# A change to a kernel

A Trainium2 kernel in raw Bass. Each change is traced through the code before it is run; then its result is given, and at the end why.

## The inputs

From the reference program:

~~~python
kernel_name = 'mk_macaron_d2_jaxref_r8_792da3'
~~~

The reference program's inputs, by name, type and shape:

~~~text
L0_attn_x: float32 [1, 2048, 128]
L0_attn_wq: float32 [128, 128]
L0_attn_wk: float32 [128, 128]
L0_attn_wv: float32 [128, 128]
L0_attn_wo: float32 [128, 128]
L0_attn_bo: float32 [128]
L0_ffn_Wr: float32 [8, 128]
L0_ffn_W1: float32 [8, 128, 512]
L0_ffn_b1: float32 [8, 512]
L0_ffn_Wo: float32 [512, 128]
L0_ffn_bo: float32 [128]
L0_ffn_gamma: float32 [128]
L0_ffn_beta: float32 [128]
L1_attn_W: float32 [384, 128]
L1_attn_b: float32 [384]
L1_ffn_W1: float32 [512, 128]
L1_ffn_b1: float32 [512]
L1_ffn_W2: float32 [128, 512]
L1_ffn_b2: float32 [128]
~~~

## The kernel

This version passes the check below. Parts that the changes do not touch are left out, as marked.

~~~python
from contextlib import ExitStack
import concourse.bass as bass
from concourse import mybir
F32 = mybir.dt.float32
BF16 = mybir.dt.bfloat16
F16 = mybir.dt.float16
I32 = mybir.dt.int32
ALU = mybir.AluOpType
ACT = mybir.ActivationFunctionType
AX = mybir.AxisListType
P = 128
T = 2048
D = 128
NB = T // P
CH = 512
NCH = T // CH
BPC = CH // P
H = 16
DH = D // H
G = 4
NG = H // G
SCALE = float(DH) ** -0.5
E = 8
HID = 512
HT = HID // P
# ... lines 26 to 31 stand in the diff
COLS = P // SLOT
MAX_ROW = TERMS * DH
MAX_PARTS = 2
MAX_UNIT = 16384.0
VW = 32
# ... lines 37 to 39 left out
    def on(self, engine):
        self.engine = engine
        return self
# ... lines 43 to 46 left out
    def wait(self):
        if self.count:
            self.engine.wait_ge(self.semaphore, self.count)
def macaron_layers(nc, x_in, wq, wk, wv, wo, bo, wr, w1, b1, wo2, bo2, gamma, beta,
# ... lines 51 to 54 left out
    def sb(name, shape, dt=F32):
        if name not in buffers:
            buffers[name] = stack.enter_context(nc.sbuf_tensor(name, shape, dt))
        return buffers[name]
    def sem(name):
        names[0] += 1
        return stack.enter_context(nc.semaphore(f"{name}_{names[0]}"))
    with stack:
        blk = stack.enter_context(nc.Block())
        psum = stack.enter_context(nc.psum_tensor("psum", [P, 8, CH], F32))
        x_res = sb("x_res", [P, NB, D])
        ident = sb("ident", [P, P])
        ident_bf = sb("ident_bf", [P, P], BF16)
        later_keys = sb("later_keys", [P, P], BF16)
        ones_mat = sb("ones_mat", [P, P])
        xn = sb("xn", [P, NB, D])
        xn_t = sb("xn_t", [P, T])
        hidden = sb("hidden", [P, 2, HT, CH])
        parts = sb("parts", [P, 8 * 2 * CH], F16)
        x_plus = sb("x_plus", [P, NB, D])
        q_slots = sb("q_slots", [P, NG, T], F16)
        k_slots = sb("k_slots", [P, H, T], F16)
# ... lines 77 to 84 left out
        qk_bias, fb1_col = bias_cols[:, 0:2], bias_cols[:, 2:2 + HT]
        wr_t = sb("wr_t", [P, E])
# ... lines 87 to 93 stand in the diff
        beta_half = sb("beta_half", [P, D])
        rank = sb("rank", [P, E])
# ... lines 96 to 104 stand in the diff
            def __init__(self, name):
                self.stats = sb(f"{name}_stats", [P, NB, 6])
                self.mean_var = sb(f"{name}_mean_var", [P, NB, 2])
                self.v = sb(f"{name}_v", [P, NB])
                self.rstd = sb(f"{name}_rstd", [P, NB])
                self.tmp = sb(f"{name}_tmp", [P, NB])
        def norm_stats(dve, own, s, src, b0, n):
            own.wait()
            for b in range(b0, b0 + n):
                own(dve.bn_stats(s.stats[:, b, :], src[:, b, :]))
            own.wait()
            for b in range(b0, b0 + n):
                own(dve.bn_aggr(s.mean_var[:, b, :], s.stats[:, b, :]))
            own.wait()
# ... lines 119 to 133 left out
        def norm_apply(dve, s, dst, src, b):
            return dve.tensor_scalar(dst[:, b, :], src[:, b, :], s.mean_var[:, b, 0:1], s.rstd[:, b:b + 1],
                                     ALU.subtract, ALU.mult)
        def bcast_blocks(tile2d, n):
            return tile2d[:, :].rearrange("p (a d) -> p a d", a=1).broadcast_to([P, n, D])
# ... lines 139 to 147 stand in the diff
                    norm_apply(dve, scratch, xn, x_res, b).then_inc(self.ready, 1)
        class Projection:
            V_BANK = 3
            def __init__(self, w_qkv, biased, norms, order):
                self.w_qkv, self.biased, self.norms, self.order = w_qkv, biased, norms, order
                self.xnt_psum, self.xnt_ready = sem("xnt_psum"), sem("xnt_ready")
                self.proj_done, self.hi_ready, self.lo_ready = sem("proj_done"), sem("hi_ready"), sem("lo_ready")
# ... lines 155 to 164 left out
            def transposes(self, pe, n):
                self.norms.wait(pe, self.order[n])
                if n >= 2:
                    pe.wait_ge(self.xnt_ready, n)
                for i in range(BPC):
                    last = pe.transpose(self.t_bank(n)[:, i * P:(i + 1) * P], xn[:, self.order[n] * BPC + i, :], ident[:, :])
                last.then_inc(self.xnt_psum, 1)
# ... lines 172 to 219 left out
        def expert_layer(first, order, given, norms, next_norms, released=None, following=None):
            s1, s2 = NormScratch("norm"), NormScratch("norm_out")
            x_parts = parts[:, 0:4 * CH].rearrange("p (n r t) -> p n r t", n=2, r=2)
            logit = sb("logit", [P, BPC, E])
            top = sb("top", [P, BPC])
            tied = sb("tied", [P, BPC, E])
            onehot = sb("onehot", [P, NB, NPART, E], BF16)
            onehot_t = sb("onehot_t", [NPART * E, 2, CH], BF16)
# ... lines 228 to 231 left out
            MASK_BANKS, DOWN_BANK, PREP_BANK = 4, 6, 7
            xnt_psum, xhi_ready, xnt_ready = sem("xnt_psum"), sem("xhi_ready"), sem("xnt_ready")
            xlo_ready = sem("xlo_ready")
            logits_done, onehot_ready = sem("logits_done"), sem("onehot_ready")
            oht_psum, oht_ready = sem("oht_psum"), sem("oht_ready")
            mask_psum, mask_ready, xmask_ready = sem("mask_psum"), sem("mask_ready"), sem("xmask_ready")
            expert_mm, experts_done = sem("expert_mm"), sem("experts_done")
            gelu_done, down_done, y_ready = sem("gelu_done"), sem("down_done"), sem("y_ready")
            pool_pre = sem("pool_pre")
            if first:
                x_loaded = [sem(f"x_loaded{n}") for n in range(2)]
                w1_loaded = [sem(f"w1_loaded{n}") for n in range(2)]
# ... lines 244 to 251 stand in the diff
                w1_in = q_slots[:, :, :].rearrange("p a t -> p (a t)").bitcast(F32).rearrange("p (e i) -> p e i", e=E)
                taken = [0]
# ... lines 254 to 264 left out
                wmax = sb("wmax", [P, 3])
                wmax_col = sb("wmax_col", [P, 1])
                wmax_row = sb("wmax_row", [1, 1])
# ... lines 268 to 270 left out
                qk_max = sb("qk_max", [P, 3])
                qk_max_row = sb("qk_max_row", [3, 1])
                qk_max_diag = sb("qk_max_diag", [3, 3])
# ... lines 274 to 281 stand in the diff
                    return bass.AP(tensor=ap.tensor, offset=ap.offset, ap=[[0, P], [1, ap.shape[0]]])
                @blk.sync
                def _(sp):
                    w1_dram = w1.rearrange("e d i -> d e i")
                    sp.dma_start(x_res[:, 0:BPC, :], x_dram[:, 0:BPC, :]).then_inc(x_loaded[0], 16)
                    sp.dma_start(w1_in[:, 0:E // 2, :], w1_dram[:, 0:E // 2, :]).then_inc(w1_loaded[0], 16)
# ... lines 288 to 291 left out
                    for dst, src in ((bo2_bc[:, :], row(bo2)),
# ... lines 293 to 297 left out
                                     (col_in[2:2 + HT, :], fb1.rearrange("(t p) -> t p", p=P)),
                                     (w_qkv0[:, 0, :], wq), (w_qkv0[:, 1, :], wk), (w_qkv0[:, 2, :], wv),
# ... lines 300 to 305 stand in the diff
                    sp.dma_start(slot_dram[0][:, TERMS, :, :],
                                 k_slots[:, 1, :]).then_inc(rest_rows_stored, 16)
                    sp.dma_start(slot_dram[1][:, TERMS, MAX_PARTS:DH, :],
# ... lines 309 to 315 stand in the diff
            def _(pe):
                def transposes(n):
                    norms.wait(pe, order[n])
                    if n >= 1:
                        pe.wait_ge(oht_ready, n)
                    for i in range(BPC):
                        last = pe.transpose(psum[:, PREP_BANK, i * P:(i + 1) * P], xn[:, order[n] * BPC + i, :], ident[:, :])
                    last.then_inc(xnt_psum, 1)
# ... lines 324 to 330 stand in the diff
                    last.then_inc(logits_done, 1)
                def choices(n):
                    pe.wait_ge(onehot_ready, n + 1)
# ... lines 334 to 361 left out
                def biases(n):
                    pe.wait_ge(oht_ready, n + 1)
# ... lines 364 to 370 stand in the diff
                    if n >= 1:
                        pe.wait_ge(y_ready, n)
# ... lines 373 to 376 left out
                    for i in range(BPC):
                        for t in range(HT):
                            last = pe.matmul(psum[:, DOWN_BANK, i * D:(i + 1) * D],
                                             hidden[:, n % 2, t, i * P:(i + 1) * P], wo2_sb[:, t, :],
                                             start=(t == 0), stop=(t == HT - 1))
                    last.then_inc(down_done, 1)
# ... lines 383 to 396 stand in the diff
                    pe.matmul(psum[:, PREP_BANK, 0:2], ones_mat[:, :], abs_sum[:, :], start=True, stop=True)
# ... lines 398 to 400 left out
                    last.then_inc(total_ready, 1)
# ... lines 402 to 413 stand in the diff
                    pe.wait_ge(oht_ready, NCH)
# ... lines 415 to 499 left out
            def _(pool):
                if first:
# ... lines 502 to 508 left out
                    pool.affine_select(out=ident_bf[:, :], in_=ident_bf[:, :], compare_op=ALU.not_equal, fill=1.0,
                                       base=0, pattern=[[-1, P]], channel_multiplier=1).then_inc(masks_done, 1)
                    pool.affine_select(out=later_keys[:, :], in_=later_keys[:, :], compare_op=ALU.is_ge, fill=NEG,
                                       base=0, pattern=[[1, P]], channel_multiplier=-1).then_inc(masks_done, 1)
                    pool.iota(rank[:, :], pattern=[[-1, E]], base=E, channel_multiplier=0,
                              allow_small_or_imprecise_dtypes=True).then_inc(masks_done, 1)
# ... lines 515 to 520 stand in the diff
                    lo, hi = order[n] * BPC, (order[n] + 1) * BPC
                    norms.wait(pool, order[n])
                    pool.tensor_tensor(x_plus[:, lo:hi, :], xn[:, lo:hi, :], bcast_blocks(bo2_bc, BPC),
                                       ALU.add).then_inc(pool_pre, 1)
                    pool.tensor_tensor(x_res[:, lo:hi, :], x_res[:, lo:hi, :], bcast_blocks(beta_half, BPC),
                                       ALU.add).then_inc(pool_pre, 1)
            @blk.vector
            def _(dve):
# ... lines 529 to 538 left out
                    def per_block(ap):
                        return ap.rearrange("p (b a) -> p b a", a=1).broadcast_to([P, BPC, E])
# ... lines 541 to 577 left out
                def scale_of_w1():
                    own(dve.memset(wmax[:, :], 0.0))
                    own.wait()
                    for half in range(2):
                        dve.wait_ge(w1_loaded[half], 16)
                        own(dve.tensor_reduce(wmax[:, half:half + 1], w1_in[:, half * E // 2:(half + 1) * E // 2, :],
                                              axis=AX.XY, op=ALU.max, apply_absolute_value=True))
# ... lines 585 to 598 stand in the diff
                                          ALU.arith_shift_right))
                    own.wait()
# ... lines 601 to 653 left out
                def qk_scales(part):
                    if part == 0:
                        own(dve.memset(qk_max[:, :], 0.0))
                        own.wait()
                        own(dve.tensor_reduce(qk_max[:, 0:1], w_qkv0[:, 0:2, :], axis=AX.XY, op=ALU.max,
                                              apply_absolute_value=True))
# ... lines 660 to 674 stand in the diff
                        own(dve.tensor_tensor(qk_scale[:, 1:2], qk_scale[:, 1:2], psum[:, PREP_BANK, P + 2:P + 3],
                                              ALU.max))
# ... lines 677 to 701 left out
                for k in range(NCH * E):
# ... lines 703 to 734 left out
                        qk_scales(0)
                    if first and n == 3 and e in (2, 4):
# ... lines 737 to 742 stand in the diff
            x_parts = parts[:, 0:4 * CH].rearrange("p (n r t) -> p n r t", n=2, r=2)
            up_done, relu_done, down_done = sem("up_done"), sem("relu_done"), sem("down_done")
            pool_pre, x_ready, stored = sem("pool_pre"), sem("x_ready"), sem("stored")
# ... lines 746 to 754 left out
                def down(n):
                    if n >= 2:
                        pe.wait_ge(x_ready, n - 1)
                    pe.wait_ge(relu_done, HT * (n + 1))
                    for i in range(BPC):
                        for t in range(HT):
                            last = pe.matmul(psum[:, 6 + n % 2, i * D:(i + 1) * D],
                                             hidden[:, n % 2, t, i * P:(i + 1) * P], tw2_t[:, t, :],
                                             start=(t == 0), stop=(t == HT - 1))
                    last.then_inc(down_done, 1)
# ... lines 765 to 806 left out
            def _(pool):
                for n in range(NCH):
                    lo, hi = order[n] * BPC, (order[n] + 1) * BPC
                    norms.wait(pool, order[n])
                    pool.tensor_tensor(x_plus[:, lo:hi, :], x_res[:, lo:hi, :], bcast_blocks(fb2_half, BPC),
                                       ALU.add).then_inc(pool_pre, 1)
# ... lines 813 to 815 left out
                def low_part(n):
                    dve.wait_ge(hi_ready, n + 1)
                    dve.scalar_tensor_tensor(out=x_parts[:, n % 2, 1, :], in0=psum[:, 4 + n % 2, :], scalar=X_SCALE,
                                             in1=x_parts[:, n % 2, 0, :], op0=ALU.mult,
                                             op1=ALU.subtract).then_inc(lo_ready, 1)
# ... lines 821 to 842 left out
            def _(sp):
                if last_layer:
                    for n in range(NCH):
                        lo, hi = order[n] * BPC, (order[n] + 1) * BPC
                        sp.wait_ge(x_ready, n + 1)
                        sp.dma_start(out_dram[:, lo:hi, :], x_res[:, lo:hi, :]).then_inc(stored, 16)
                    sp.wait_ge(stored, 16 * NCH)
# ... lines 850 to 900 left out
        def attention_layer(proj, layer, projected, given, next_norms, next_given, released):
# ... lines 902 to 1182 left out
            def _(pool):
                for n in range(1, NCH):
                    pool.wait_ge(parts_stored[n % 2], 16 * 2 * TERMS * (n // 2 + 1))
                    for h in range(G):
                        load_k_rows(pool, proj.order[n], h).then_inc(k_landed[proj.order[n] - 1], 16)
            @blk.sync
            def _(sp):
# ... lines 1190 to 1215 left out
                for i in range(4):
                    sp.wait_ge(negmax_landed[i], 16 * MAX_PARTS * len(STEPS[i::4]))
            return ring_read, len(ring_no)
# ... lines 1219 to 1230 stand in the diff
        'L0_ffn_b1', 'L0_ffn_Wo', 'L0_ffn_bo', 'L0_ffn_gamma', 'L0_ffn_beta', 'L1_attn_W', 'L1_attn_b', 'L1_ffn_W1',
        'L1_ffn_b1', 'L1_ffn_W2', 'L1_ffn_b2']
# ... lines 1233 to 1248 left out
~~~

## The check

Each version is built for the chip and then run in the instruction-level simulator with its race detector on. The run must end, and the outputs must be finite and agree with the reference within bounds. A version can fail by a data race, a semaphore race, a deadlock, NaN or inf, wrong values, a read of memory that it has not written, or a refusal by the build. The simulator fills memory that was never written with NaN and refuses most reads of bytes that still belong to an earlier tile. The race detector takes semaphore waits and drains, with what follows from them, as order. Queue order serves between TensorE's matmuls and transposes, except in the row-tile case below; on another engine it does not order a compute instruction's write after an earlier compute instruction's read, whatever the distance. It also counts as data races, when nothing orders them, two engines on one PSUM bank and 32-partition quadrant, reads included; two matmuls from different row tiles of one tiling mode into one bank and quadrant; and two Pool instructions in which different Q7 cores both read or both write the same 16 partitions, the cores being counted from each operand's start partition. A wait on an engine's compute instruction covers its earlier compute instructions. Most reads of SBUF or PSUM bytes last written under another tensor's name are refused, padding included.

## Change 1, to the kernel above

~~~diff
--- before.py
+++ after.py
@@ -26,6 +26,9 @@
 X_SCALE = 4096.0
 NEG = -1.0e30
 NPART = 3
+TILES = 24
+TGROUPS = TILES // BPC
+assert TILES >= NB + E - 1
 TERMS = 3
 Q_PARTS, K_PARTS = (0, 1, 0), (0, 0, 1)
 SLOT = 32
@@ -87,7 +90,7 @@
         w1_parts = sb("w1_parts", [P, E, 2, HID], F16)
         w1_scale = sb("w1_scale", [P, 1])
         unscale = sb("unscale", [P, 1])
-        b1_parts = sb("b1_parts", [NPART * E, HID], BF16)
+        b1_parts = sb("b1_parts", [P, HID], BF16)
         wo2_sb = sb("wo2_sb", [P, HT, D])
         bo2_bc = sb("bo2_bc", [P, D])
         gamma_half = sb("gamma_half", [P, D])
@@ -96,9 +99,19 @@
         tw1_t = sb("tw1_t", [P, HT, P], F16)
         tw2_t = sb("tw2_t", [P, HT, D])
         fb2_half = sb("fb2_half", [P, D])
+        ones_bf = sb("ones_bf", [P, P], BF16)
+        earlier = sb("earlier", [P, P], BF16)
+        region_rows = sb("region_rows", [P, E], BF16)
+        tile_rank = sb("tile_rank", [P, TILES])
+        expert_no = sb("expert_no", [P, 1])
+        expert_rows = sb("expert_rows", [E, NPART * E])
+        tile_experts = sb("tile_experts", [P, TILES], BF16)
         dve_chain = Chain(sem("dve_own"))
+        sorting_set = sem("sorting_set")
         qk_scaled = sem("qk_scaled")
         slot_dram = [nc.dram_tensor(f"{n}_rows", [H, TERMS + 1, DH, T], F16, kind="Internal").ap() for n in ("q", "k")]
+        region_dram = nc.dram_tensor("expert_regions", [E * T, D], F32, kind="Internal").ap()
+        sorted_dram = nc.dram_tensor("sorted_rows", [TILES * P, D], F32, kind="Internal").ap()
         x_dram = x_in[0].rearrange("(b p) d -> p b d", p=P)
         out_dram = out[0].rearrange("(b p) d -> p b d", p=P)
         class NormScratch:
@@ -139,9 +152,12 @@
         class Norms:
             def __init__(self, name, order):
                 self.ready, self.order = sem(name), order
+                self.arrived = None
             def wait(self, engine, chunk):
                 engine.wait_ge(self.ready, BPC * (self.order.index(chunk) + 1))
             def make(self, dve, own, scratch, chunk):
+                if self.arrived:
+                    dve.wait_ge(self.arrived[chunk], 16 * BPC)
                 norm_stats(dve, own, scratch, x_res, chunk * BPC, BPC)
                 norm_rstd(dve, own, scratch, 1e-5, chunk * BPC, BPC)
                 for b in range(chunk * BPC, (chunk + 1) * BPC):
@@ -244,8 +260,8 @@
                 router_loaded, later_loaded = sem("router_loaded"), sem("later_loaded")
                 N_LATER = 16
                 masks_zeroed, masks_done, slots_set = sem("masks_zeroed"), sem("masks_done"), sem("slots_set")
-                wmax_ready, wmax_turned, wmax_one, wmax_all = sem("wmax_ready"), sem("wmax_turned"), sem("wmax_one"), sem("wmax_all")
-                wr_turned, wr_ready, w1_split = sem("wr_turned"), sem("wr_ready"), sem("w1_split")
+                weights_on_pe, weights_on_dve = sem("weights_on_pe"), sem("weights_on_dve")
+                w1_split = sem("w1_split")
                 b1_split_ready, b1_moved = sem("b1_split_ready"), sem("b1_moved")
                 sums_ready, total_ready, tern_ready, tern_turned, tern_copied = (
                     sem("sums_ready"), sem("total_ready"), sem("tern_ready"), sem("tern_turned"), sem("tern_copied"))
@@ -274,8 +290,7 @@
                 qk_scale = sb("qk_scale", [P, 2])
                 qk_exponent = sb("qk_exponent", [P, 2])
                 qk_unscale = sb("qk_unscale", [P, 2])
-                qk_max_ready, qk_max_turned, qk_diag_ready, qk_max_all = (
-                    sem("qk_max_ready"), sem("qk_max_turned"), sem("qk_diag_ready"), sem("qk_max_all"))
+                qk_on_pe, qk_on_dve = sem("qk_on_pe"), sem("qk_on_dve")
                 rest_rows_stored = sem("rest_rows_stored")
             if first:
                 def row(ap):
@@ -300,6 +315,7 @@
                                      (wo_sb[:, :], wo), (bo_bc[:, :], row(bo)), (bv_bc[:, :], row(ab[2 * D:3 * D]))):
                         sp.dma_start(dst, src).then_inc(later_loaded, 16)
                     sp.wait_ge(b1_split_ready, 1)
+                    sp.wait_ge(sorting_set, 2)
                     for r in range(NPART):
                         sp.dma_start(b1_parts[r * E:(r + 1) * E, :], b1_split[:, r, :]).then_inc(b1_moved, 16)
                     sp.wait_ge(slots_set, 2)
@@ -309,7 +325,12 @@
                                  k_slots[0:H * (DH - MAX_PARTS), 1, :]).then_inc(rest_rows_stored, 16)
                     sp.dma_start(slot_dram[1][:, TERMS, 0:MAX_PARTS, :],
                                  k_slots[0:H * MAX_PARTS, 0, :]).then_inc(rest_rows_stored, 16)
-                    sp.wait_ge(rest_rows_stored, 16 * 3)
+                    zeros = k_slots[:, 2:2 + H // 2, :].rearrange("p h t -> p (h t)").bitcast(F32)
+                    for half in range(2):
+                        rows = slice(half * E * T // 2, (half + 1) * E * T // 2)
+                        sp.dma_start(region_dram[rows, :].rearrange("(p r) d -> p (r d)", p=P),
+                                     zeros).then_inc(rest_rows_stored, 16)
+                    sp.wait_ge(rest_rows_stored, 16 * 5)
                     sp.wait_ge(b1_moved, 16 * NPART)
                     sp.wait_ge(later_loaded, 16 * N_LATER)
             @blk.tensor
@@ -324,7 +345,7 @@
                 def logits(n):
                     pe.wait_ge(xnt_ready, n + 1)
                     if first and n == 0:
-                        pe.wait_ge(wr_ready, 1)
+                        pe.wait_ge(weights_on_dve, 2)
                     for i in range(BPC):
                         last = pe.matmul(psum[:, PREP_BANK, i * E:(i + 1) * E], xn_t[:, n * CH + i * P:n * CH + (i + 1) * P],
                                          wr_t[:, :], start=True, stop=True)
@@ -364,7 +385,7 @@
                     if first and n == 0:
                         pe.wait_ge(b1_moved, 16 * NPART)
                     for t in range(HT):
-                        pe.matmul(psum[:, t, :], b1_parts[:, t * P:(t + 1) * P], onehot_t[:, n % 2, :],
+                        pe.matmul(psum[:, t, :], b1_parts[0:NPART * E, t * P:(t + 1) * P], onehot_t[:, n % 2, :],
                                   start=False, stop=True).then_inc(experts_done, 1)
                 def down(n):
                     pe.wait_ge(gelu_done, HT * (n + 1))
@@ -383,14 +404,14 @@
                 def weights_max():
                     pe.wait_ge(masks_done, 5)
                     pe.wait_ge(router_loaded, 32)
-                    pe.transpose(psum[:, 1, 0:E], wr_in, ident[0:E, 0:E]).then_inc(wr_turned, 1)
+                    pe.transpose(psum[:, 1, 0:E], wr_in, ident[0:E, 0:E]).then_inc(weights_on_pe, 1)
                     transposes(0)
-                    pe.wait_ge(wmax_ready, 1)
-                    pe.transpose(psum[0:1, 0, 0:P], wmax_col[:, :], ident[:, :]).then_inc(wmax_turned, 1)
+                    pe.wait_ge(weights_on_dve, 1)
+                    pe.transpose(psum[0:1, 0, 0:P], wmax_col[:, :], ident[:, :]).then_inc(weights_on_pe, 1)
                     logits(0)
-                    pe.wait_ge(wmax_one, 1)
+                    pe.wait_ge(weights_on_dve, 3)
                     pe.matmul(psum[:, 0, P:P + 1], ones_mat[0:1, :], wmax_row[:, :], start=True,
-                              stop=True).then_inc(wmax_all, 1)
+                              stop=True).then_inc(weights_on_pe, 1)
                 def other_weights_a():
                     pe.wait_ge(oht_ready, 3)
                     pe.wait_ge(sums_ready, 2)
@@ -402,12 +423,12 @@
                 def qk_scales(part):
                     if part == 0:
                         pe.wait_ge(tern_copied, 1)
-                        pe.wait_ge(qk_max_ready, 1)
-                        pe.transpose(psum[0:3, PREP_BANK, 0:P], qk_max[:, :], ident[:, :]).then_inc(qk_max_turned, 1)
+                        pe.wait_ge(qk_on_dve, 1)
+                        pe.transpose(psum[0:3, PREP_BANK, 0:P], qk_max[:, :], ident[:, :]).then_inc(qk_on_pe, 1)
                     else:
-                        pe.wait_ge(qk_diag_ready, 1)
+                        pe.wait_ge(qk_on_dve, 2)
                         pe.matmul(psum[:, PREP_BANK, P:P + 3], ones_mat[0:3, :], qk_max_diag[:, :], start=True,
-                                  stop=True).then_inc(qk_max_all, 1)
+                                  stop=True).then_inc(qk_on_pe, 1)
                 def other_weights_b():
                     pe.wait_ge(tern_ready, 2)
                     pe.wait_ge(y_ready, 2)
@@ -515,6 +536,23 @@
                     pool.memset(k_slots[:, :, :].rearrange("p h t -> p (h t)").bitcast(I32), 0).then_inc(slots_set, 1)
                     pool.wait_ge(slots_set, 1)
                     pool.memset(k_slots[0:H * MAX_PARTS, 0, :], MAX_UNIT).then_inc(slots_set, 1)
+                    pool.memset(b1_parts[:, :], 0.0).then_inc(sorting_set, 1)
+                    pool.memset(tile_experts[:, :], 0.0).then_inc(sorting_set, 1)
+                    pool.memset(ones_bf[:, :], 1.0).then_inc(sorting_set, 1)
+                    pool.memset(earlier[:, :], 1.0).then_inc(sorting_set, 1)
+                    pool.memset(region_rows[:, :], 0.0).then_inc(sorting_set, 1)
+                    pool.iota(tile_rank[:, :], pattern=[[1, TILES]], base=0, channel_multiplier=0,
+                              allow_small_or_imprecise_dtypes=True).then_inc(sorting_set, 1)
+                    pool.iota(expert_no[:, :], pattern=[[0, 1]], base=0, channel_multiplier=1,
+                              allow_small_or_imprecise_dtypes=True).then_inc(sorting_set, 1)
+                    pool.wait_ge(masks_done, 5)
+                    for r in range(NPART):
+                        pool.tensor_copy(expert_rows[:, r * E:(r + 1) * E], ident[0:E, 0:E]).then_inc(sorting_set, 1)
+                    pool.wait_ge(sorting_set, 7 + NPART)
+                    pool.affine_select(out=earlier[:, :], in_=earlier[:, :], compare_op=ALU.is_gt, fill=0.0,
+                                       base=0, pattern=[[1, P]], channel_multiplier=-1).then_inc(sorting_set, 1)
+                    pool.iota(region_rows[0:1, :], pattern=[[T, E]], base=0, channel_multiplier=0,
+                              allow_small_or_imprecise_dtypes=True).then_inc(sorting_set, 1)
                     pool.wait_ge(later_loaded, 16 * N_LATER)
                     pool.wait_ge(sums_ready, 2)
                 for n in range(NCH):
@@ -585,14 +623,14 @@
                     dve.wait_ge(router_loaded, 32)
                     own(dve.tensor_reduce(wmax[0:E, 2:3], b1_in, axis=AX.X, op=ALU.max, apply_absolute_value=True))
                     own.wait()
-                    dve.tensor_reduce(wmax_col[:, :], wmax[:, :], axis=AX.X, op=ALU.max).then_inc(wmax_ready, 1)
-                    dve.wait_ge(wr_turned, 1)
-                    dve.tensor_copy(wr_t[:, :], psum[:, 1, 0:E]).then_inc(wr_ready, 1)
-                    dve.wait_ge(wmax_turned, 1)
-                    dve.tensor_reduce(wmax_row[:, :], psum[0:1, 0, 0:P], axis=AX.X, op=ALU.max).then_inc(wmax_one, 1)
+                    dve.tensor_reduce(wmax_col[:, :], wmax[:, :], axis=AX.X, op=ALU.max).then_inc(weights_on_dve, 1)
+                    dve.wait_ge(weights_on_pe, 1)
+                    dve.tensor_copy(wr_t[:, :], psum[:, 1, 0:E]).then_inc(weights_on_dve, 1)
+                    dve.wait_ge(weights_on_pe, 2)
+                    dve.tensor_reduce(wmax_row[:, :], psum[0:1, 0, 0:P], axis=AX.X, op=ALU.max).then_inc(weights_on_dve, 1)
                     rest_of_x(0)
                     choose(0)
-                    dve.wait_ge(wmax_all, 1)
+                    dve.wait_ge(weights_on_pe, 3)
                     own(dve.tensor_scalar(wmax_col[:, :], psum[:, 0, P:P + 1], 2.0 ** -100, None, ALU.max))
                     own.wait()
                     own(dve.tensor_scalar(exponent[:, :].bitcast(I32), wmax_col[:, :].bitcast(I32), 23, None,
@@ -660,15 +698,15 @@
                         own(dve.tensor_reduce(qk_max[:, 1:2], w_qkv1[:, 0:2, :], axis=AX.XY, op=ALU.max,
                                               apply_absolute_value=True))
                         dve.tensor_reduce(qk_max[:, 2:3], bias_cols[:, 0:2], axis=AX.X, op=ALU.max,
-                                          apply_absolute_value=True).then_inc(qk_max_ready, 1)
+                                          apply_absolute_value=True).then_inc(qk_on_dve, 1)
                     elif part == 1:
-                        dve.wait_ge(qk_max_turned, 1)
+                        dve.wait_ge(qk_on_pe, 1)
                         own(dve.tensor_reduce(qk_max_row[:, :], psum[0:3, PREP_BANK, 0:P], axis=AX.X, op=ALU.max))
                         own.wait()
                         dve.tensor_scalar(qk_max_diag[:, :], ident[0:3, 0:3], qk_max_row[:, 0:1], None,
-                                          ALU.mult).then_inc(qk_diag_ready, 1)
+                                          ALU.mult).then_inc(qk_on_dve, 1)
                     else:
-                        dve.wait_ge(qk_max_all, 1)
+                        dve.wait_ge(qk_on_pe, 2)
                         own(dve.tensor_scalar(qk_scale[:, :], psum[:, PREP_BANK, P:P + 2], float(D), 2.0 ** -30,
                                               ALU.mult, ALU.max))
                         own.wait()
@@ -737,6 +775,337 @@
                         qk_scales(e // 2)
                 finish(NCH - 1)
             return y_ready, NCH
+        def sorted_expert_layer(order, given, norms, next_norms, next_given, released):
+            s1, s2 = NormScratch("norm"), NormScratch("norm_out")
+            x_parts = parts[:, 0:4 * CH].rearrange("p (n r t) -> p n r t", n=2, r=2)
+            x_sorted = q_slots[:, :, :].rearrange("p g t -> p (g t)").bitcast(F32)[:, 0:TILES * D].rearrange(
+                "p (k d) -> p k d", d=D)
+            logit = sb("logit", [P, BPC, E])
+            top = sb("top", [P, BPC])
+            tied = sb("tied", [P, BPC, E])
+            onehot = sb("onehot", [P, NB, NPART, E], BF16)
+            before = sb("before", [P, E], BF16)
+            chunk_sum = sb("chunk_sum", [P, E])
+            place_f = sb("place_f", [P, NB])
+            place = sb("place", [P, NB], I32)
+            back_e = sb("back_e", [P, NB, E])
+            back_f = sb("back_f", [P, NB])
+            back = sb("back", [P, NB], I32)
+            tiles_i = sb("tiles_i", [E, 2], I32)
+            tiles_bf = sb("tiles_bf", [E, 1], BF16)
+            first_tile = sb("first_tile", [E, 2])
+            tile_shift = sb("tile_shift", [E, 1])
+            shift_diag = sb("shift_diag", [E, E])
+            from_first = sb("from_first", [E, TILES])
+            tile_choice = sb("tile_choice", [E, TILES])
+            tile_f = sb("tile_f", [1, TILES])
+            tile_i = sb("tile_i", [1, 2, TILES], I32)
+            T_BANKS, DOWN_BANK, LOGIT_BANK, RANK_BANK = 4, 6, 7, 6
+            xnt_psum, xnt_ready, logits_done = sem("xnt_psum"), sem("xnt_ready"), sem("logits_done")
+            onehot_ready, ranked, placed, counted = sem("onehot_ready"), sem("ranked"), sem("placed"), sem("counted")
+            table_psum, table_step, table_ready, back_ready = (
+                sem("table_psum"), sem("table_step"), sem("table_ready"), sem("back_ready"))
+            scattered = sem("scattered")
+            group_moved = [sem(f"group_moved{n}") for n in range(TGROUPS)]
+            LANDED, STORED = 16 * BPC, 16 * BPC + 16
+            sorted_psum, hi_ready, lo_ready = sem("sorted_psum"), sem("hi_ready"), sem("lo_ready")
+            experts_done, gelu_done, down_done = sem("experts_done"), sem("gelu_done"), sem("down_done")
+            joined, y_ready, y_normed, y_scaled = sem("joined"), sem("y_ready"), sem("y_normed"), sem("y_scaled")
+            arrived = [sem(f"rows_arrived{c}") for c in range(NCH)]
+            beta_added = sem("beta_added")
+            next_norms.arrived = arrived
+            def slots_of_group(n):
+                return (n % NCH) * BPC, (n % NCH + 1) * BPC
+            count_psum, first_psum, back_psum = psum[0:E, 0, 0:1], psum[0:E, 1, 0:1], psum[:, 7, 0:E]
+            expert_psum, shift_psum = psum[0:1, 2, 0:TILES], psum[0:1, 2, TILES:2 * TILES]
+            choice_psum = psum[0:NPART * E, 2, 2 * TILES:3 * TILES]
+            @blk.tensor
+            def _(pe):
+                def transposes(n):
+                    norms.wait(pe, order[n])
+                    if n >= 2:
+                        pe.wait_ge(xnt_ready, n - 1)
+                    for i in range(BPC):
+                        last = pe.transpose(psum[:, T_BANKS + n % 2, i * P:(i + 1) * P], xn[:, order[n] * BPC + i, :],
+                                            ident[:, :])
+                    last.then_inc(xnt_psum, 1)
+                def logits(n):
+                    pe.wait_ge(xnt_ready, n + 1)
+                    for i in range(BPC):
+                        last = pe.matmul(psum[:, LOGIT_BANK, i * E:(i + 1) * E],
+                                         xn_t[:, n * CH + i * P:n * CH + (i + 1) * P], wr_t[:, :], start=True, stop=True)
+                    last.then_inc(logits_done, 1)
+                def ranks(n):
+                    pe.wait_ge(onehot_ready, n + 1)
+                    if n == 0:
+                        pe.wait_ge(sorting_set, 9 + NPART)
+                    for i in range(BPC):
+                        out_i = psum[:, RANK_BANK, i * E:(i + 1) * E]
+                        pe.matmul(out_i, ones_bf[:, :], region_rows[:, :], start=True, stop=False)
+                        if n:
+                            pe.matmul(out_i, ones_bf[:, :], before[:, :], start=False, stop=False)
+                        for j in range(i):
+                            pe.matmul(out_i, ones_bf[:, :], onehot[:, n * BPC + j, 0, :], start=False, stop=False)
+                        last = pe.matmul(out_i, earlier[:, :], onehot[:, n * BPC + i, 0, :], start=False, stop=True)
+                    last.then_inc(ranked, 1)
+                def tile_table():
+                    pe.wait_ge(counted, 1)
+                    pe.matmul(count_psum, before[:, :], ones_bf[:, 0:1], start=True, stop=True).then_inc(table_psum, 1)
+                    pe.wait_ge(table_step, 1)
+                    pe.matmul(first_psum, earlier[0:E, 0:E], tiles_bf[:, :], start=True,
+                              stop=True).then_inc(table_psum, 1)
+                    pe.wait_ge(table_step, 2)
+                    pe.matmul(expert_psum, expert_no[0:E, :], tile_choice[:, :], start=True, stop=True)
+                    pe.matmul(shift_psum, tile_shift[:, :], tile_choice[:, :], start=True, stop=True)
+                    pe.matmul(choice_psum, expert_rows[:, :], tile_choice[:, :], start=True,
+                              stop=True).then_inc(table_psum, 1)
+                    pe.wait_ge(table_step, 3)
+                    pe.matmul(back_psum, ones_mat[0:E, :], shift_diag[:, :], start=True, stop=True).then_inc(table_psum, 1)
+                def sorted_transposes(n):
+                    pe.wait_ge(group_moved[n], LANDED)
+                    if n < 2:
+                        pe.wait_ge(xnt_ready, NCH)
+                    else:
+                        pe.wait_ge(lo_ready, n - 1)
+                    for i in range(BPC):
+                        last = pe.transpose(psum[:, T_BANKS + n % 2, i * P:(i + 1) * P], x_sorted[:, n * BPC + i, :],
+                                            ident[:, :])
+                    last.then_inc(sorted_psum, 1)
+                def experts(n):
+                    if n == 0:
+                        pe.wait_ge(table_ready, 2)
+                    chosen = [pe.value_load(tile_i[0:1, 0, n * BPC + i:n * BPC + i + 1], min_val=0, max_val=E - 1)
+                              for i in range(BPC)]
+                    pe.wait_ge(lo_ready, n + 1)
+                    for t in range(HT):
+                        if n >= 1:
+                            pe.wait_ge(gelu_done, HT * (n - 1) + t + 1)
+                        pe.matmul(psum[:, t, :], b1_parts[:, t * P:(t + 1) * P],
+                                  tile_experts[:, n * BPC:(n + 1) * BPC].rearrange("p (k a) -> p k a", a=1).broadcast_to(
+                                      [P, BPC, P]), start=True, stop=False)
+                        for i in range(BPC):
+                            for wp, xp in ((0, 0), (0, 1), (1, 0)):
+                                weights = w1_parts[:, bass.ds(chosen[i], 1), wp, t * P:(t + 1) * P]
+                                last = pe.matmul(psum[:, t, i * P:(i + 1) * P], weights.rearrange("p a i -> p (a i)"),
+                                                 x_parts[:, n % 2, xp, i * P:(i + 1) * P], start=False,
+                                                 stop=(i, wp) == (BPC - 1, 1))
+                        last.then_inc(experts_done, 1)
+                def down(n):
+                    pe.wait_ge(gelu_done, HT * (n + 1))
+                    if n >= 1:
+                        pe.wait_ge(y_ready, n)
+                    for i in range(BPC):
+                        for t in range(HT):
+                            last = pe.matmul(psum[:, DOWN_BANK, i * D:(i + 1) * D],
+                                             hidden[:, n % 2, t, i * P:(i + 1) * P], wo2_sb[:, t, :],
+                                             start=(t == 0), stop=(t == HT - 1))
+                    last.then_inc(down_done, 1)
+                pe.wait_ge(*released)
+                transposes(0)
+                logits(0)
+                for n in range(NCH):
+                    if n + 1 < NCH:
+                        transposes(n + 1)
+                    ranks(n)
+                    if n + 1 < NCH:
+                        logits(n + 1)
+                tile_table()
+                sorted_transposes(0)
+                for n in range(TGROUPS):
+                    experts(n)
+                    if n + 1 < TGROUPS:
+                        sorted_transposes(n + 1)
+                    if n >= 1:
+                        down(n - 1)
+                down(TGROUPS - 1)
+            @blk.scalar
+            def _(act):
+                def high_part(n):
+                    act.wait_ge(sorted_psum, n + 1)
+                    if n >= 2:
+                        act.wait_ge(experts_done, HT * (n - 1))
+                    act.activation(x_parts[:, n % 2, 0, :], psum[:, T_BANKS + n % 2, :], ACT.Copy,
+                                   scale=X_SCALE).then_inc(hi_ready, 1)
+                for n in range(NCH):
+                    act.wait_ge(xnt_psum, n + 1)
+                    act.copy(xn_t[:, n * CH:(n + 1) * CH], psum[:, T_BANKS + n % 2, :]).then_inc(xnt_ready, 1)
+                high_part(0)
+                for n in range(TGROUPS):
+                    for t in range(HT):
+                        act.wait_ge(experts_done, n * HT + t + 1)
+                        if n >= 2:
+                            act.wait_ge(down_done, n - 1)
+                        act.activation(hidden[:, n % 2, t, :], psum[:, t, :], ACT.Gelu,
+                                       scale=unscale[:, 0:1]).then_inc(gelu_done, 1)
+                        if t == 0 and n + 1 < TGROUPS:
+                            high_part(n + 1)
+            @blk.gpsimd
+            def _(pool):
+                def join(n):
+                    lo, hi = slots_of_group(n)
+                    pool.wait_ge(group_moved[n], LANDED)
+                    if n >= NCH:
+                        pool.wait_ge(y_normed, n - NCH + 1)
+                    pool.tensor_tensor(x_plus[:, lo:hi, :], x_sorted[:, n * BPC:(n + 1) * BPC, :], bcast_blocks(bo2_bc, BPC),
+                                       ALU.add).then_inc(joined, 1)
+                def scale(n):
+                    lo, hi = slots_of_group(n)
+                    pool.wait_ge(y_normed, n + 1)
+                    pool.tensor_tensor(xn[:, lo:hi, :], xn[:, lo:hi, :], bcast_blocks(gamma_half, BPC),
+                                       ALU.mult).then_inc(y_scaled, 1)
+                for n in range(NCH):
+                    lo, hi = order[n] * BPC, (order[n] + 1) * BPC
+                    norms.wait(pool, order[n])
+                    pool.tensor_tensor(x_res[:, lo:hi, :], x_res[:, lo:hi, :], bcast_blocks(beta_half, BPC),
+                                       ALU.add).then_inc(beta_added, 1)
+                    pool.wait_ge(placed, n + 1)
+                    for i in range(BPC):
+                        b = n * BPC + i
+                        pool.indirect_dma_start(out=region_dram, out_offset=bass.IndirectOffsetOnAxis(place[:, b:b + 1], 0),
+                                                in_=xn[:, lo + i, :], in_offset=None).then_inc(scattered, 16)
+                join(0)
+                join(1)
+                for n in range(TGROUPS):
+                    scale(n)
+                    if n + 2 < TGROUPS:
+                        join(n + 2)
+                pool.wait_ge(back_ready, 1)
+                pool.wait_ge(beta_added, NCH)
+                for n in range(TGROUPS):
+                    pool.wait_ge(group_moved[n], STORED)
+                for c in next_norms.order:
+                    for i in range(BPC):
+                        b = order.index(c) * BPC + i
+                        pool.indirect_dma_start(out=x_res[:, c * BPC + i, :], out_offset=None, in_=sorted_dram,
+                                                in_offset=bass.IndirectOffsetOnAxis(back[:, b:b + 1], 0),
+                                                compute_op=ALU.add).then_inc(arrived[c], 16)
+            @blk.vector
+            def _(dve):
+                own = dve_chain.on(dve)
+                def choose(n):
+                    def per_block(ap):
+                        return ap.rearrange("p (b a) -> p b a", a=1).broadcast_to([P, BPC, E])
+                    dve.wait_ge(logits_done, n + 1)
+                    own(dve.tensor_copy(logit[:, :, :], psum[:, LOGIT_BANK, 0:BPC * E].rearrange(
+                        "p (b e) -> p b e", e=E)))
+                    own.wait()
+                    own(dve.tensor_reduce(top[:, :], logit[:, :, :], axis=AX.X, op=ALU.max))
+                    own.wait()
+                    own(dve.tensor_tensor(tied[:, :, :], logit[:, :, :], per_block(top[:, :]), ALU.is_ge))
+                    own.wait()
+                    rank_b = rank[:, :].rearrange("p (a e) -> p a e", a=1).broadcast_to([P, BPC, E])
+                    own(dve.tensor_tensor(tied[:, :, :], tied[:, :, :], rank_b, ALU.mult))
+                    own.wait()
+                    own(dve.tensor_reduce(top[:, :], tied[:, :, :], axis=AX.X, op=ALU.max))
+                    own.wait()
+                    own(dve.tensor_tensor(onehot[:, n * BPC:(n + 1) * BPC, 0, :], tied[:, :, :], per_block(top[:, :]),
+                                          ALU.is_equal))
+                    own.wait()
+                    dve.sem_inc(onehot_ready, 1)
+                def take_places(n):
+                    blocks = slice(n * BPC, (n + 1) * BPC)
+                    dve.wait_ge(ranked, n + 1)
+                    own(dve.tensor_tensor(tied[:, :, :], psum[:, RANK_BANK, 0:BPC * E].rearrange(
+                        "p (b e) -> p b e", e=E), onehot[:, blocks, 0, :], ALU.mult))
+                    own.wait()
+                    own(dve.tensor_reduce(place_f[:, blocks], tied[:, :, :], axis=AX.X, op=ALU.add))
+                    own.wait()
+                    dve.tensor_copy(place[:, blocks], place_f[:, blocks]).then_inc(placed, 1)
+                    own(dve.tensor_reduce(chunk_sum[:, :], onehot[:, blocks, 0, :].rearrange("p b e -> p e b"), axis=AX.X,
+                                          op=ALU.add))
+                    own.wait()
+                    if n == 0:
+                        own(dve.tensor_copy(before[:, :], chunk_sum[:, :]))
+                    else:
+                        own(dve.tensor_tensor(before[:, :], before[:, :], chunk_sum[:, :], ALU.add))
+                    own.wait()
+                def tile_table():
+                    dve.sem_inc(counted, 1)
+                    dve.wait_ge(table_psum, 1)
+                    own(dve.tensor_scalar(tiles_i[:, 0:1], count_psum, float(P - 1), None, ALU.add))
+                    own.wait()
+                    own(dve.tensor_scalar(tiles_i[:, 1:2], tiles_i[:, 0:1], 7, None, ALU.arith_shift_right))
+                    own.wait()
+                    dve.tensor_copy(tiles_bf[:, :], tiles_i[:, 1:2]).then_inc(table_step, 1)
+                    dve.wait_ge(table_psum, 2)
+                    own(dve.tensor_copy(first_tile[:, 0:1], first_psum))
+                    own.wait()
+                    own(dve.tensor_tensor(first_tile[:, 1:2], first_tile[:, 0:1], tiles_i[:, 1:2], ALU.add))
+                    own(dve.scalar_tensor_tensor(out=tile_shift[:, :], in0=expert_no[0:E, :], scalar=float(NB),
+                                                 in1=first_tile[:, 0:1], op0=ALU.mult, op1=ALU.subtract))
+                    own(dve.tensor_scalar(from_first[:, :], tile_rank[0:E, :], first_tile[:, 0:1], None, ALU.is_ge))
+                    own.wait()
+                    dve.scalar_tensor_tensor(out=tile_choice[:, :], in0=tile_rank[0:E, :], scalar=first_tile[:, 1:2],
+                                             in1=from_first[:, :], op0=ALU.is_lt, op1=ALU.mult).then_inc(table_step, 1)
+                    dve.tensor_scalar(shift_diag[:, :], ident[0:E, 0:E], tile_shift[:, 0:1], float(-P), ALU.mult,
+                                      ALU.mult).then_inc(table_step, 1)
+                    dve.wait_ge(table_psum, 3)
+                    own(dve.tensor_tensor(tile_f[:, :], shift_psum, tile_rank[0:1, :], ALU.add))
+                    own.wait()
+                    dve.tensor_scalar(tile_i[:, 1, :], tile_f[:, :], float(P), None, ALU.mult).then_inc(table_ready, 1)
+                    own(dve.tensor_copy(tile_i[:, 0, :], expert_psum))
+                    own.wait()
+                    dve.tensor_copy(tile_experts[0:NPART * E, :], choice_psum).then_inc(table_ready, 1)
+                def ways_back():
+                    dve.wait_ge(table_psum, 4)
+                    own(dve.tensor_tensor(back_e[:, :, :], onehot[:, :, 0, :],
+                                          back_psum.rearrange("p (a e) -> p a e", a=1).broadcast_to([P, NB, E]), ALU.mult))
+                    own.wait()
+                    own(dve.tensor_reduce(back_f[:, :], back_e[:, :, :], axis=AX.X, op=ALU.add))
+                    own.wait()
+                    dve.tensor_tensor(back[:, :], back_f[:, :], place_f[:, :], ALU.add).then_inc(back_ready, 1)
+                def low_part(n):
+                    dve.wait_ge(hi_ready, n + 1)
+                    dve.scalar_tensor_tensor(out=x_parts[:, n % 2, 1, :], in0=psum[:, T_BANKS + n % 2, :], scalar=X_SCALE,
+                                             in1=x_parts[:, n % 2, 0, :], op0=ALU.mult,
+                                             op1=ALU.subtract).then_inc(lo_ready, 1)
+                def finish(n):
+                    lo, hi = slots_of_group(n)
+                    dve.wait_ge(down_done, n + 1)
+                    dve.wait_ge(joined, n + 1)
+                    dve.tensor_tensor(x_plus[:, lo:hi, :], psum[:, DOWN_BANK, :].rearrange("p (b d) -> p b d", d=D),
+                                      x_plus[:, lo:hi, :], ALU.add).then_inc(y_ready, 1)
+                    dve.wait_ge(y_ready, n + 1)
+                    norm_stats(dve, own, s2, x_plus, lo, BPC)
+                    norm_rstd(dve, own, s2, 1e-12, lo, BPC)
+                    if n == 0:
+                        dve.wait_ge(scattered, 16 * NB)
+                    if n >= NCH:
+                        dve.wait_ge(group_moved[n - NCH], STORED)
+                    for b in range(lo, hi):
+                        last = norm_apply(dve, s2, xn, x_plus, b)
+                        if b < hi - 1:
+                            own(last)
+                    last.then_inc(y_normed, 1)
+                if given < 1:
+                    norms.make(dve, own, s1, order[0])
+                for n in range(NCH):
+                    choose(n)
+                    if given <= n + 1 < NCH:
+                        norms.make(dve, own, s1, order[n + 1])
+                    take_places(n)
+                tile_table()
+                ways_back()
+                low_part(0)
+                for n in range(TGROUPS):
+                    if n + 1 < TGROUPS:
+                        low_part(n + 1)
+                    finish(n)
+                for c in next_norms.order[:next_given]:
+                    next_norms.make(dve, own, s1, c)
+            @blk.sync
+            def _(sp):
+                sp.wait_ge(table_ready, 1)
+                sp.wait_ge(scattered, 16 * NB)
+                for k in range(TILES):
+                    start = sp.value_load(tile_i[0:1, 1, k:k + 1], min_val=0, max_val=E * T - P)
+                    sp.dma_start(x_sorted[:, k, :], region_dram[bass.ds(start, P), :]).then_inc(group_moved[k // BPC], 16)
+                for n in range(TGROUPS):
+                    lo, hi = slots_of_group(n)
+                    sp.wait_ge(y_scaled, n + 1)
+                    sp.dma_start(sorted_dram[n * CH:(n + 1) * CH, :].rearrange("(k p) d -> p k d", p=P),
+                                 xn[:, lo:hi, :]).then_inc(group_moved[n], 16)
+            return y_ready, TGROUPS
         def ternary_layer(last_layer, order, given, norms, next_norms, released, following=None):
             s1 = NormScratch("norm")
             xnt_psum, hi_ready, lo_ready = sem("xnt_psum"), sem("hi_ready"), sem("lo_ready")
@@ -1219,12 +1588,12 @@
         UP, DOWN = (0, 1, 2, 3), (3, 2, 1, 0)
         BETWEEN, TURNING = (3, 2, 0, 1), (0, 3, 1, 2)
         orders = (UP, UP, BETWEEN, TURNING, TURNING, DOWN)
-        norms = [Norms(f"xn_ready{i}", order) for i, order in enumerate((UP, UP, BETWEEN, BETWEEN, TURNING, DOWN))]
+        norms = [Norms(f"xn_ready{i}", order) for i, order in enumerate((UP, UP, BETWEEN, TURNING, TURNING, DOWN))]
         projections = {1: Projection(w_qkv0, False, norms[1], orders[1]), 4: Projection(w_qkv1, True, norms[4], orders[4])}
         released = expert_layer(True, orders[0], 0, norms[0], norms[1], following=projections[1])
         released = attention_layer(projections[1], 0, True, 3, norms[2], 2, released)
-        released = expert_layer(False, orders[2], 2, norms[2], norms[3], released)
-        released = ternary_layer(False, orders[3], 3, norms[3], norms[4], released, projections[4])
+        released = sorted_expert_layer(orders[2], 2, norms[2], norms[3], 1, released)
+        released = ternary_layer(False, orders[3], 1, norms[3], norms[4], released, projections[4])
         released = attention_layer(projections[4], 1, False, 3, norms[5], 2, released)
         ternary_layer(True, orders[5], 2, norms[5], None, released)
 _INS = ['L0_attn_x', 'L0_attn_wq', 'L0_attn_wk', 'L0_attn_wv', 'L0_attn_wo', 'L0_attn_bo', 'L0_ffn_Wr', 'L0_ffn_W1',
~~~

### Trace

1. Hunks in order.
- Constants: TILES=24, TGROUPS=6, assert 24 >= 16+7.
- Setup buffers: b1_parts grows to 128 partitions. New are ones_bf, earlier, region_rows, tile_rank, expert_no, expert_rows, tile_experts, sorting_set, region_dram and sorted_dram.
- Norms gains `arrived`.
- Semaphores merge: six into weights_on_pe/dve, four into qk_on_pe/dve.
- Sync block: waits sorting_set 2, adds two zero stores, and waits 16*5.
- Bias matmul: slices rows 0:24.
- PE and DVE blocks: take the merged names. Pool gains the memsets, iotas and copies.
- sorted_expert_layer is new: banks 0-7, q_slots viewed as x_sorted.
- The call list changes norms[3] to TURNING and passes given 1.

2. Merged counters. PE raises weights_on_pe at the wr transpose (1), wmax transpose (2) and broadcast (3). DVE waits 1, 2, 3 in that order. DVE raises weights_on_dve at wmax_col, wr_t, wmax_row; PE waits 1, then 2 in `logits(0)`, then 3. Each counter has one raising engine, and the two alternate without a cycle. qk: DVE 1, PE 1, DVE 2, PE 2; consistent.

3. sorting_set. b1_parts 1, tile_experts 2, ones_bf 3, earlier 4, region_rows 5, tile_rank 6, expert_no 7, copies 8-10, affine_select 11, iota 12. `wait_ge(sorting_set, 7 + NPART)` is 10 and precedes the rewrites of earlier and region_rows; `9 + NPART` is 12. The Trainium skill warns that consecutive Pool instructions do not order the Q7 cores; the wait at 10 handles that, and every operand starts at partition 0. Sync's wait for 2 puts the b1 row DMAs after the b1_parts memset. Pool waits for nothing from sync before these memsets except masks_done, its own counter, so there is no cycle.

4. Zero fill. `k_slots[:, 2:10, :]` is 16384 f16, or 8192 f32, per partition. Half the region is 8192 rows of 128 f32 over 128 partitions, also 8192. slots_set 2 precedes it. Does the fill reach the Pool scatters in order? Sync waits all 80 before its attention work. Those sync lines are left out; attention data flows through that queue on to PE, DVE and `placed`, so nothing printed contradicts it.

5. Place arithmetic. earlier[p,j]=1 for j>p, so `lhsT.T @ rhs` counts strictly earlier rows. region_rows holds 2048e in row 0 only, up to 14336, exact in bf16. `before` holds per-partition counts of at most 16. For n=0 the before term is skipped; for n=3 it sums chunks 0-2. Each `out_i` opens with start=True after the previous slice is finished, so clearing the bank's bits does no harm.

6. Tile table. tiles=(count+127)>>7. tile_shift=16e-first. Start=(k+16e-first)*128, at most 16256, which is max_val. An unused tile has no choice: expert 0, start 128k, finite rows. back=place-128*(16e-first)=128*first+rank. The largest tile total is 23, within 24. The 24 tiles are six groups of 512 rows, so all of sorted_dram is written.

7. Bank 6 and 7 hazards. ranks(n) waits onehot_ready n+1, issued after take_places(n-1) read bank 6. logits(n+1) follows ranks(n), hence choose(n)'s read of bank 7. `before` is rewritten only after ranked n+1. Bank 2 is reused by experts(0) after table_ready 2, when DVE has read shift, expert and choice. Bank 7 for back_psum waits table_step 3. down(0) reuses bank 6 after `counted`. All three bank-2 matmuls have K=8 at partition 0, the same row tile.

8. Main pipeline. sorted_transposes(0),(1) wait xnt_ready 4; group 2 waits lo_ready 1, so low_part(0) has left bank 4. high_part(2) waits experts_done 4. experts(1) bank t waits gelu_done t+1. The gelu of n=2 waits down_done 1. Could it lock? PE order is experts0, st1, experts1, st2, down0, experts2. experts2 needs lo_ready 3, after finish(0), which needs down_done 1 and joined 1. Both are already available. Last: down(5) after gelu 24 and y_ready 5. No cycle appears.

9. Slot reuse. finish(4) writes xn slots 0-3 after group_moved[0] reaches 80. The store needs y_scaled 1, from scale(0), queued before join(2). join(4) waits y_normed 1, so x_plus, mean_var and rstd of finish(0) are free, and finish(4) inherits that through joined 5. finish(0) waits scattered 256 before overwriting xn. Can the 64 in group_moved be met by a store? The store lies causally behind the Pool and PE waits for 64, so only the four loads meet it.

10. Return path. Pool waits for STORED on every group, back_ready and beta_added 4, then gathers into separate x_res blocks. The skill warns that an accumulating DMA must not overlap another access of the same bytes. beta_added and the earlier norms.wait cover prior accesses, and `arrived[c]` at 64 covers later reads. Scatter rows are unique, as that page demands. Sixteen scatters are in flight together, to disjoint rows; how the detector views runtime offsets is not shown.

11. DVE same-engine order. Every chained read has own.wait between. tile_choice and shift_diag read values already waited for. ways_back reads place_f, counted in own. chunk_sum is f32, so the bf16 `before` is not a reduce output. x_sorted bytes keep the name q_slots; 3072 f32 fit in 4096. PE read q_slots before table_psum, so the sync loads come after.

12. Legality. experts' bias uses tile_experts with a stride-0 broadcast [128,4,128] into 512 columns, one bank; rows 24-127 of both operands are zero. Weights use a register offset on dim 1, partition dim untouched. The semaphore total grows by about eleven against the lines shown, and the total itself cannot be formed; register counts likewise. SBUF growth is about 2 KiB per partition.

13. The ternary layer receives given 1 and norms[3] in TURNING order, matching orders[3]; its make calls are left out, but `Norms.make` itself waits arrived.

14. Weighing. No fault was followed to a failure. The riskiest new access is the accumulating gather into x_res, closed by `pool.wait_ge(group_moved[n], STORED)`, beta_added and arrived. Remaining doubt lies in build limits and the detector's handling of dynamic addresses. The forecast is a pass.

Verdict before the run: it passes the check (chance of passing: 73 in 100).

### Result

The version passed the check. It also gave the right result on a Trainium2 chip.

## Why change 1 passed

A near version produced NaN or inf:

~~~text
NonfiniteError: expert_regions has 3328 nan elements, 20.3125%
~~~

From that version to this one:

~~~diff
--- before.py
+++ after.py
@@ -111,4 +111,6 @@
         qk_scaled = sem("qk_scaled")
         slot_dram = [nc.dram_tensor(f"{n}_rows", [H, TERMS + 1, DH, T], F16, kind="Internal").ap() for n in ("q", "k")]
+        region_dram = nc.dram_tensor("expert_regions", [E * T, D], F32, kind="Internal").ap()
+        sorted_dram = nc.dram_tensor("sorted_rows", [TILES * P, D], F32, kind="Internal").ap()
         x_dram = x_in[0].rearrange("(b p) d -> p b d", p=P)
         out_dram = out[0].rearrange("(b p) d -> p b d", p=P)
@@ -324,5 +326,10 @@
                     sp.dma_start(slot_dram[1][:, TERMS, 0:MAX_PARTS, :],
                                  k_slots[0:H * MAX_PARTS, 0, :]).then_inc(rest_rows_stored, 16)
-                    sp.wait_ge(rest_rows_stored, 16 * 3)
+                    zeros = k_slots[:, 2:2 + H // 2, :].rearrange("p h t -> p (h t)").bitcast(F32)
+                    for half in range(2):
+                        rows = slice(half * E * T // 2, (half + 1) * E * T // 2)
+                        sp.dma_start(region_dram[rows, :].rearrange("(p r) d -> p (r d)", p=P),
+                                     zeros).then_inc(rest_rows_stored, 16)
+                    sp.wait_ge(rest_rows_stored, 16 * 5)
                     sp.wait_ge(b1_moved, 16 * NPART)
                     sp.wait_ge(later_loaded, 16 * N_LATER)
@@ -769,6 +776,4 @@
                 finish(NCH - 1)
             return y_ready, NCH
-        region_dram = nc.dram_tensor("expert_regions", [E * T, D], F32, kind="Internal").ap()
-        sorted_dram = nc.dram_tensor("sorted_rows", [TILES * P, D], F32, kind="Internal").ap()
         def sorted_expert_layer(order, given, norms, next_norms, next_given, released):
             s1, s2 = NormScratch("norm"), NormScratch("norm_out")
~~~

Loads take whole tiles, scatters write single rows. `region_dram[bass.ds(start, P), :]` fetches 128 rows, while an expert's rows fill only its count from row 2048e upward. The last tile of an expert is normally part filled, and an unused tile takes expert 0's weights but reads the 128 rows from row 128k, which lie in expert 1's block because the 2048 tokens already use at least 16 tiles.

Every such row must hold something finite. The two stores of `zeros` write it: each moves 8192 f32 per partition over 128 partitions, that is 8192 of the 16384 region rows. The slots 2 to 9 of `k_slots` are zero once `slots_set` reaches 2. `sp.wait_ge(rest_rows_stored, 16 * 5)` holds the sync queue until both landed, ahead of the tile loads on that queue. The order against the Pool scatters runs through attention lines left out.

The near version lacks the two stores and waits 16 * 3. Its message counts 3328 NaN elements, 20.3125%, so 16384 elements were read: one 128 by 128 tile. 3328 / 128 = 26 rows never written beside 102 scattered ones, most likely a part-filled last tile. The rule comes from the stated check: unwritten memory is NaN. The declarations merely moved up. What stale rows would do on a chip was not run.

The trace in hindsight. Step 4 decides it: it sizes the zero fill correctly (8192 f32 per partition on both sides) and names its wait. Step 6 draws on it with "finite rows", but only for an unused tile; the part-filled last tile of an expert, which likely produced the near version's 26 NaN rows, is never named, and step 14 ranks the gather as the riskiest access instead.

No step's conclusion is false, but step 3 misplaces a wait: of the printed lines, `pool.wait_ge(slots_set, 1)` precedes the new memsets and `pool.wait_ge(masks_done, 5)` follows them; both are Pool's own counters, so its finding of no cycle stands. Recounted: 16256, 23 tiles, 80 for `STORED`, eleven more semaphores and about 2 KiB all hold.

Steps 4, 11 and 13 rest partly on left-out lines. The pass settles the doubts of steps 10 and 12 over runtime offsets and build limits for this version, in the checker; the chip run separately gave the right result.

To carry over. When a change scatters rows into a DRAM buffer and reads it back in fixed whole tiles, check which store writes the tail of each part-filled tile and every unused tile, and which wait puts that store before the scatter and the load.
